# A change to a kernel

A Trainium2 kernel in Tile for eight cores. Each change is traced through the code before it is run; then its result is given, and at the end why.

## The inputs

From the reference program:

~~~python
kernel_name = 'mk_xattn_ffn_d1_seqx_r4_966a7a'
~~~

The reference program's inputs, by name, type and shape, before any split over the cores:

~~~text
x: bfloat16 [4, 512, 512]
ctx_512: bfloat16 [4, 512, 128]
L0_xattn_W: bfloat16 [1, 256]
L0_xattn_b: bfloat16 [1]
L0_ffn_gate_w: bfloat16 [16, 512]
L0_ffn_expert_gate_up: bfloat16 [16, 704, 512]
L0_ffn_expert_down: bfloat16 [16, 512, 352]
L0_ffn_shared_gate_up: bfloat16 [2816, 512]
L0_ffn_shared_down: bfloat16 [512, 1408]
L0_ffn_shared_gate_vec: bfloat16 [1, 512]
~~~

## The kernel

This version passes the check below.

~~~python
import numpy as np
import ml_dtypes
import concourse.bass as bass
from concourse import mybir
from concourse.replica_groups import get_dma_mask_from_physical, logical_to_physical_core_id
BF = mybir.dt.bfloat16
F32 = mybir.dt.float32
ALU = mybir.AluOpType
ACT = mybir.ActivationFunctionType
P = 128
H = 512
KT = 4
E = 16
I = 352
SI = 1408
C = 96
NT = 2
LIMIT = 96.5
G8 = [list(range(8))]
def input_shard_spec():
    return {
        "x": (("core_a", "core_b"), "hbm", None),
        "ctx_512": (("core_a", "core_b"), None, None),
    }
C1 = 64
C2 = 32
def _route(arm):
    rank = arm.logical % 8
    cores = [logical_to_physical_core_id(arm.logical - rank + r) for r in range(8)]
    masks = [get_dma_mask_from_physical(c, cores[0]) for c in cores]
    return rank, cores[0] % 8, masks[rank], sum(bin(m).count("1") for m in masks)
def _consts():
    p = np.arange(P)
    ident = np.eye(P)
    upper = (p[:, None] < p[None, :]).astype(np.float32)
    iota = np.broadcast_to(np.concatenate([np.arange(1, 65), -np.arange(33, 97)])[None, :], (P, P))
    sel = np.zeros((2 * E, 4, P))
    for a in range(2):
        for m in range(P):
            r = m // 16
            sel[2 * r + a, a, m] = 1
            sel[16 + 2 * r + a, 2 + a, m] = 1
    cb = np.concatenate([upper, iota], axis=1)
    cf = np.zeros((P, 9), np.float32)
    for j in range(4):
        cf[:, j] = 16 * j + (p % 16) + 1
        cf[:, 4 + j] = -(16 * (j + 2) + (p % 16) + 1)
    cf[:, 8] = -0.5
    bf = ml_dtypes.bfloat16
    return ident.astype(bf), cb.astype(bf), sel.reshape(2 * E, 4 * P).astype(bf), cf
def kernel(tc, ins, outs):
    nc = tc.nc
    x, ctx = ins["x"], ins["ctx_512"]
    W, b = ins["L0_xattn_W"], ins["L0_xattn_b"]
    gate_w, egu, edn = ins["L0_ffn_gate_w"], ins["L0_ffn_expert_gate_up"], ins["L0_ffn_expert_down"]
    sgu, sdn, svec = ins["L0_ffn_shared_gate_up"], ins["L0_ffn_shared_down"], ins["L0_ffn_shared_gate_vec"]
    id_np, cb_np, sel_np, cf_np = _consts()
    id_d = nc.inline_tensor(id_np, name="ident")
    cb_d = nc.inline_tensor(cb_np, name="cbf")
    sel_d = nc.inline_tensor(sel_np, name="sel")
    cf_d = nc.inline_tensor(cf_np, name="cf32")
    with (
        tc.sbuf_pool(name="one", bufs=1) as one,
        tc.sbuf_pool(name="wk", bufs=3) as wk,
        tc.psum_pool(name="ps", bufs=1) as ps,
    ):
        def psum(tag, bufs, dtype=F32):
            return ps.tile([P, 512 if dtype == F32 else 1024], dtype, tag=tag, bufs=bufs, name=tag)
        def gu(dtype=F32):
            return psum("gu", 4, dtype)
        def dn(dtype=F32):
            return psum("dn", 2, dtype)
        x_t = [one.tile([P, H], BF, name=f"x{t}") for t in range(NT)]
        cx = one.tile([P, 4, P], BF, name="cx")
        ident = one.tile([P, P], BF, name="ident")
        cb = one.tile([P, cb_np.shape[1]], BF, name="cb")
        cf = one.tile([P, 9], F32, name="cf")
        wij = one.tile([P, 2], BF, name="wij")
        bt = one.tile([P, 1], BF, name="bt")
        gw = one.tile([E + 1, H], BF, name="gw")
        nc.scalar.dma_start(out=cx[:], in_=ctx[0].rearrange("(n p) d -> p n d", p=P))
        nc.sync.dma_start(out=ident[:], in_=id_d[:, :])
        nc.scalar.dma_start(out=gw[:E], in_=gate_w[:, :])
        nc.sync.dma_start(out=x_t[0][:], in_=x[0, 0:P, :])
        nc.scalar.dma_start(out=gw[E:E + 1], in_=svec[:, :])
        nc.sync.dma_start(out=x_t[1][:], in_=x[0, P:2 * P, :])
        with nc.allow_non_contiguous_dma(reason="tiny column loads"):
            nc.gpsimd.dma_start(out=wij[:], in_=W[0].rearrange("(n p) -> p n", p=P))
            nc.gpsimd.dma_start(out=bt[:], in_=b[:].unsqueeze(0).to_broadcast([P, 1]))
        nc.gpsimd.dma_start(out=cf[:], in_=cf_d[:, :])
        nc.gpsimd.dma_start(out=cb[:], in_=cb_d[:, :])
        sel = one.tile([2 * E, 4, P], BF, name="sel")
        nc.gpsimd.dma_start(out=sel[:], in_=sel_d[:, :].rearrange("p (n m) -> p n m", n=4))
        upper = cb[:, 0:128]
        iota = cb[:, 128:256]
        ones = one.tile([P, P], BF, name="ones")
        nc.gpsimd.memset(ones[:], 1.0)
        sguT = one.tile([P, KT, 2 * SI], BF, name="sguT")
        sdnT = one.tile([P, SI // P, H], BF, name="sdnT")
        for lo, hi in ((0, 256), (256, 768), (768, 1408)):
            for o in (0, SI):
                nc.sync.dma_start_transpose(out=sguT[:, :, o + lo:o + hi], in_=sgu[o + lo:o + hi, :])
        eguT = [one.tile([P, KT, 2 * I], BF, name=f"eguT{a}") for a in range(2)]
        ednT = [one.tile([P, 3, H], BF, name=f"ednT{a}") for a in range(2)]
        nc.sync.dma_start_transpose(out=sdnT[:], in_=sdn[:, :])
        first = nc.sync.partition_id() * 2
        egu_rows, edn_rows = egu[:, :, :].flatten_outer_dims(), edn[:, :, :].flatten_outer_dims()
        for a in range(2):
            nc.sync.dma_start_transpose(out=eguT[a][:], in_=egu_rows[bass.ds((first + a) * (2 * I), 2 * I), :])
        for a in range(2):
            rows = bass.ds((first + a) * H, H)
            nc.sync.dma_start_transpose(out=ednT[a][:, 0:2, :], in_=edn_rows[rows, 0:256])
            nc.sync.dma_start_transpose(out=ednT[a][:, 2, :], in_=edn_rows[rows, 224:352])
        EN = mybir.EngineType
        V, G, A, T = nc.vector, nc.gpsimd, nc.scalar, nc.tensor
        def tile1(shape, dtype, name):
            return one.tile(shape, dtype, name=name)
        cxT = tile1([P, 4, P], BF, "cxT")
        wjb, wib, hb = tile1([P, P], BF, "wjb"), tile1([P, P], BF, "wib"), tile1([P, 1], F32, "hb")
        sjb, sib = tile1([P, 4], F32, "sjb"), tile1([P, NT], F32, "sib")
        thT = tile1([P, KT, 256], F32, "thT")
        th = [wk.tile([P, H], F32, name="th", bufs=2) for _ in range(NT)]
        xT = [wk.tile([P, KT, P], BF, name="xT", bufs=2) for _ in range(NT)]
        gwT, gwc = tile1([P, KT, E + 1], BF, "gwT"), tile1([P, KT, E + 1], F32, "gwc")
        gwh = tile1([P, 2, KT, E + 1], BF, "gwh")
        def pair(shape, dtype, name):
            return [one.tile(shape, dtype, name=f"{name}{t}") for t in range(NT)]
        s6 = pair([P, 6], F32, "s6")
        mv1, mv2 = pair([P, 2], F32, "mv1"), pair([P, 2], F32, "mv2")
        ve, rs1, rs2, sas = pair([P, 1], F32, "ve"), pair([P, 1], F32, "rs1"), pair([P, 1], F32, "rs2"), pair([P, 1], F32, "sas")
        lx, ls, mx = pair([P, E + 1], F32, "lx"), pair([P, E + 1], F32, "ls"), pair([P, 8], F32, "mx")
        z, hh, x1 = pair([P, H], F32, "z"), pair([P, H], BF, "hh"), pair([P, H], F32, "x1")
        mask, pw = pair([P, E], BF, "mask"), pair([P, 2 * E], BF, "pw")
        gat = pair([P, E, C1], BF, "gat")
        nb, nm, hr, ex, em = pair([P, 1], F32, "nb"), pair([P, 1], F32, "nm"), pair([P, 1], F32, "hr"), pair([P, E], F32, "ex"), pair([P, E], F32, "em")
        es, rs, sg, sb = pair([P, 1], F32, "es"), pair([P, 1], F32, "rs"), pair([P, 1], F32, "sg"), pair([P, 1], F32, "sb")
        gsig = tile1([P, NT], F32, "gsig")
        load, peak, okay = tile1([P, 3 * E], F32, "load"), tile1([P, 1], F32, "peak"), tile1([P, 1], F32, "okay")
        flag, wfull = tile1([P, 1], mybir.dt.int32, "flag"), pair([P, E], F32, "wfull")
        warm, blank = tile1([P, 1], F32, "warm"), tile1([P, P], BF, "blank")
        hT = tile1([P, KT, NT * P], BF, "hT")
        allo = [one.tile([P, 8, H], BF, name="allo0"), one.tile([P, 2, 8, 256], BF, name="allo1")]
        shm = one.tile([P, SI // P, 256], BF, name="shm")
        up = {}
        def shared_up(i, t=None):
            if i not in up:
                up[i] = gu(), gu()
            pg, pu = up[i]
            c = slice(0, 256) if t is None else slice(t * P, (t + 1) * P)
            for ptile, off in ((pg, 0), (pu, SI)):
                for k in range(KT):
                    nc.tensor.matmul(
                        ptile[:, c], lhsT=sguT[:, k, off + i * P:off + (i + 1) * P], rhs=hT[:, k, c],
                        start=(k == 0), stop=(k == KT - 1),
                    )
            if t == 0:
                return
            sg = wk.tile([P, 256], BF, name="sgs")
            nc.scalar.activation(out=sg[:], in_=pg[:, :256], func=ACT.Silu)
            nc.vector.tensor_tensor(out=shm[:, i, :], in0=pu[:, :256], in1=sg[:], op=ALU.mult)
        def bn(src, t):
            V.bn_stats(out=s6[t][:], in_=src)
        def aggr(mv, t):
            V.bn_aggr(out=mv[t][:], in_=s6[t][:])
        def veps(mv, t, eps):
            V.tensor_scalar(out=ve[t][:], in0=mv[t][:, 1:2], scalar1=eps, scalar2=None, op0=ALU.add)
        def rstd(dst, t):
            G.tensor_tensor(out=dst[t][:], in0=ve[t][:], in1=cf[:, 8:9], op=ALU.pow)
        def small(eng, out, in0, s1, s2=None, op0=ALU.mult, op1=None):
            if op1 is None:
                eng.tensor_scalar(out=out, in0=in0, scalar1=s1, scalar2=None, op0=op0)
            else:
                eng.tensor_scalar(out=out, in0=in0, scalar1=s1, scalar2=s2, op0=op0, op1=op1)
        def onehot(eng, t, q):
            eng.tensor_tensor(
                out=gat[t][:, 8 * q:8 * q + 8, :],
                in0=iota[:, t * C1:(t + 1) * C1].unsqueeze(1).to_broadcast([P, 8, C1]),
                in1=pw[t][:, 8 * q:8 * q + 8].unsqueeze(2).to_broadcast([P, 8, C1]), op=ALU.is_equal,
            )
        def four(tp, dst, eng):
            cp = eng.copy if eng is A else eng.tensor_copy
            cp(out=dst, in_=tp[:, :512].rearrange("p (k m) -> p k m", k=4))
        with tc.manual_schedule(engines={EN.PE, EN.Activation, EN.DVE, EN.Pool}):
            V.memset(warm[:], 0.0)
            V.memset(allo[1][:], 0.0)
            A.activation(out=warm[:], in_=warm[:], func=ACT.Tanh)
            V.memset(blank[:], 0.0)
            lead = gu()
            T.matmul(lead[:, :P], lhsT=blank[:], rhs=blank[:], start=True, stop=True)
            own = (nc.tensor.partition_id() % 2) * 2
            T.matmul(lead[:, P:2 * P], lhsT=blank[:], rhs=blank[:], start=True, stop=True)
            G.tensor_copy(out=wib[:], in_=wij[:, 0:1].to_broadcast([P, P]))
            small(G, hb[:], bt[:], 0.5)
            G.tensor_copy(out=wjb[:], in_=wij[:, 1:2].to_broadcast([P, P]))
            tp = gu(BF)
            for n in range(4):
                T.transpose(tp[:, n * P:(n + 1) * P], cx[:, n, :], ident[:])
            four(tp, cxT[:], V)
            bn(x_t[0][:], 0)
            cols = dn()
            for n in range(4):
                T.matmul(cols[:, n:n + 1], lhsT=cxT[:, n, :], rhs=wij[:, 1:2], start=True, stop=True)
            A.activation(out=sjb[:], in_=cols[:, :4], func=ACT.Identity, bias=hb[:], scale=0.5)
            si = psum("sc", 2)
            T.matmul(
                si[:, :256].rearrange("p (n m) -> p n m", n=2), lhsT=wib[:], rhs=cxT[:, bass.ds(own, 2), :],
                start=True, stop=True,
            )
            colt = dn()
            for t in range(NT):
                T.matmul(colt[:, t:t + 1], lhsT=cxT[:, bass.ds(own + t, 1), :], rhs=wij[:, 0:1], start=True, stop=True)
            tpg = gu(BF)
            for k in range(KT):
                T.transpose(tpg[:, k * 32:k * 32 + E + 1], gw[:, k * P:(k + 1) * P], ident[:E + 1, :E + 1])
            V.tensor_copy(out=gwT[:], in_=tpg[:, :128].rearrange("p (k e) -> p k e", k=KT)[:, :, :E + 1])
            aggr(mv1, 0)
            tpx = [gu(BF), gu(BF)]
            for k in range(KT):
                T.transpose(tpx[0][:, k * P:(k + 1) * P], x_t[0][:, k * P:(k + 1) * P], ident[:])
            gs = gu()
            for k in range(KT):
                T.matmul(gs[:, :E + 1], lhsT=ones[:], rhs=gwT[:, k, :], start=(k == 0), stop=(k == KT - 1))
            sj = psum("sc", 2)
            T.matmul(sj[:], lhsT=wjb[:], rhs=cxT[:].rearrange("p n m -> p (n m)"), start=True, stop=True)
            for k in range(KT):
                T.transpose(tpx[1][:, k * P:(k + 1) * P], x_t[1][:, k * P:(k + 1) * P], ident[:])
            for k in range(KT):
                A.activation(out=thT[:, k, :], in_=si[:, :256], func=ACT.Tanh, bias=sjb[:, k:k + 1], scale=0.5)
                if k == 0:
                    A.activation(out=sib[:], in_=colt[:, :NT], func=ACT.Identity, bias=hb[:], scale=0.5)
            for t in range(NT):
                A.activation(out=th[t][:], in_=sj[:], func=ACT.Tanh, bias=sib[:, t:t + 1], scale=0.5)
            four(tpx[0], xT[0][:], V)
            veps(mv1, 0, 1e-5)
            rstd(rs1, 0)
            V.scalar_tensor_tensor(
                out=gwc[:], in0=gs[:, :E + 1].unsqueeze(1).to_broadcast([P, KT, E + 1]), scalar=-1.0 / H,
                in1=gwT[:], op0=ALU.mult, op1=ALU.add,
            )
            bn(x_t[1][:], 1)
            V.tensor_copy(out=gwh[:, 0], in_=gwc[:])
            aggr(mv1, 1)
            V.tensor_tensor(out=gwh[:, 1], in0=gwc[:], in1=gwh[:, 0], op=ALU.subtract)
            veps(mv1, 1, 1e-5)
            rstd(rs1, 1)
            small(V, sas[0][:], rs1[0][:], 0.4 / 0.3, 1.0 / 0.3, ALU.mult, ALU.add)
            four(tpx[1], xT[1][:], A)
            lgt, lgx = [gu(), gu()], [dn(), dn()]
            for t in range(NT):
                for k in range(KT):
                    T.matmul(
                        lgt[t][:, :E + 1], lhsT=thT[:, k, t * P:(t + 1) * P], rhs=gwc[:, k, :],
                        start=(k == 0), stop=(k == KT - 1),
                    )
                for n in range(2):
                    for k in range(KT):
                        T.matmul(
                            lgx[t][:, :E + 1], lhsT=xT[t][:, k, :], rhs=gwh[:, n, k, :],
                            start=(n == 0 and k == 0), stop=(n == 1 and k == KT - 1),
                        )
            def zz(eng, t):
                eng.scalar_tensor_tensor(
                    out=z[t][:], in0=x_t[t][:], scalar=sas[t][:], in1=th[t][:], op0=ALU.mult, op1=ALU.add
                )
            def logits(t):
                V.tensor_tensor(out=ls[t][:], in0=lgt[t][:, :E + 1], in1=lx[t][:], op=ALU.add)
            def top(t):
                V.max(out=mx[t][:], in_=ls[t][:, :E])
            def choose(t):
                V.tensor_scalar(out=mask[t][:], in0=ls[t][:, :E], scalar1=mx[t][:, 3:4], scalar2=None, op0=ALU.is_ge)
            def prefix(t):
                pp = dn() if t else gu()
                T.matmul(pp[:, :E], lhsT=upper, rhs=mask[t][:], start=True, stop=True)
                return pp
            def slots(t, pp):
                V.scalar_tensor_tensor(
                    out=pw[t][:, 0:E], in0=pp[:, :E], scalar=float(-C if t else 1), in1=mask[t][:], op0=ALU.add, op1=ALU.mult
                )
            def idle(n):
                for _ in range(n):
                    T.matmul(lgx[1][:, P:2 * P], lhsT=blank[:], rhs=blank[:], start=True, stop=True)
            def norm2(t):
                A.activation(out=hh[t][:], in_=z[t][:], func=ACT.Identity, bias=nb[t][:], scale=rs2[t][:])
                tp = dn(BF) if t else gu(BF)
                for k in range(KT):
                    T.transpose(tp[:, k * P:(k + 1) * P], hh[t][:, k * P:(k + 1) * P], ident[:])
                return tp
            def expo(t):
                small(V, nm[t][:], mx[t][:, 0:1], rs2[t][:], -1.0, ALU.mult, ALU.mult)
                small(V, hr[t][:], rs2[t][:], 0.5)
                A.activation(out=ex[t][:], in_=ls[t][:, :E], func=ACT.Exp, bias=nm[t][:], scale=rs2[t][:])
                A.activation(out=sg[t][:], in_=ls[t][:, E:E + 1], func=ACT.Tanh, scale=hr[t][:])
            zz(V, 0)
            bn(z[0][:], 0)
            small(V, sas[1][:], rs1[1][:], 0.4 / 0.3, 1.0 / 0.3, ALU.mult, ALU.add)
            small(V, lx[0][:], lgx[0][:, :E + 1], sas[0][:])
            aggr(mv2, 0)
            logits(0)
            veps(mv2, 0, 1e-5 / 0.09)
            top(0)
            rstd(rs2, 0)
            choose(0)
            pp0 = prefix(0)
            zz(V, 1)
            small(V, nb[0][:], mv2[0][:, 0:1], rs2[0][:], -1.0, ALU.mult, ALU.mult)
            tph = [norm2(0), None]
            slots(0, pp0)
            bn(z[1][:], 1)
            small(V, lx[1][:], lgx[1][:, :E + 1], sas[1][:])
            aggr(mv2, 1)
            logits(1)
            veps(mv2, 1, 1e-5 / 0.09)
            rstd(rs2, 1)
            top(1)
            expo(0)
            four(tph[0], hT[:, :, 0:P], A)
            choose(1)
            onehot(V, 0, 0)
            small(V, nb[1][:], mv2[1][:, 0:1], rs2[1][:], -1.0, ALU.mult, ALU.mult)
            idle(4)
            pp1 = prefix(1)
            idle(4)
            shared_up(0, 0)
            tph[1] = norm2(1)
            slots(1, pp1)
            onehot(V, 1, 0)
            shared_up(1, 0)
            expo(1)
            A.activation(out=warm[:], in_=warm[:], func=ACT.Silu)
            idle(2)
            four(tph[1], hT[:, :, P:2 * P], V)
            onehot(V, 0, 1)
            onehot(V, 1, 1)
            cnt = dn()
            for t in range(NT):
                T.matmul(cnt[:, t * E:(t + 1) * E], lhsT=ones[:], rhs=mask[t][:], start=True, stop=True)
            small(V, load[:, 0:2 * E], cnt[:, :2 * E], C / C1)
            V.scalar_tensor_tensor(
                out=load[:, 2 * E:], in0=load[:, 0:E], scalar=C1 / C, in1=cnt[:, E:2 * E], op0=ALU.mult, op1=ALU.add
            )
            V.reduce_max(out=peak[:], in_=load[:], axis=mybir.AxisListType.X)
            small(V, okay[:], peak[:], LIMIT, None, ALU.is_le)
            small(V, flag[:], peak[:], LIMIT, None, ALU.is_gt)
            for t in range(NT):
                small(V, gsig[:, t:t + 1], sg[t][:], 0.5, 0.5, ALU.mult, ALU.add)
                V.scalar_tensor_tensor(
                    out=em[t][:], in0=ex[t][:], scalar=1.0, in1=mask[t][:], op0=ALU.mult, op1=ALU.mult, accum_out=es[t][:]
                )
            for t in range(NT):
                V.reciprocal(out=rs[t][:], in_=es[t][:])
                small(G, sb[t][:], mv1[t][:, 0:1], rs1[t][:], -0.4, ALU.mult, ALU.mult)
            for t in range(NT):
                small(V, wfull[t][:], em[t][:], rs[t][:])
                small(V, pw[t][:, E:2 * E], wfull[t][:], okay[:])
                small(G, sb[t][:], sb[t][:], 0.3, None, ALU.add)
                G.tensor_scalar(out=x1[t][:], in0=z[t][:], scalar1=0.3, scalar2=sb[t][:], op0=ALU.mult, op1=ALU.add)
        send1 = one.tile([P, 2, 8, KT, C1], BF, name="send1")
        send2 = one.tile([P, 8, KT, 2 * C2], BF, name="send2")
        recv1 = one.tile([P, 2, 8, KT, C1], BF, name="recv1")
        recv2 = one.tile([P, 8, KT, 2, C2], BF, name="recv2")
        def gather(g):
            pt = psum("sc", 2)
            q, k = divmod(g, KT)
            if q < 2:
                nc.tensor.matmul(
                    pt[:], lhsT=hh[0][:, k * P:(k + 1) * P],
                    rhs=gat[0][:, 8 * q:8 * q + 8, :].rearrange("p e c -> p (e c)"), start=True, stop=False,
                )
                nc.tensor.matmul(
                    pt[:].rearrange("p (e c) -> p e c", e=8)[:, :, C2:C1], lhsT=hh[1][:, k * P:(k + 1) * P],
                    rhs=gat[1][:, 8 * q:8 * q + 8, 0:C2], start=False, stop=True,
                )
                dst = send1[:, :, 4 * q:4 * q + 4, k, :]
            else:
                nc.tensor.matmul(
                    pt[:], lhsT=hh[1][:, k * P:(k + 1) * P], rhs=gat[1][:, :, C2:C1], start=True, stop=True,
                )
                cp = nc.vector.tensor_copy if k % 2 else nc.scalar.copy
                cp(out=send2[:, :, k, :], in_=pt[:].rearrange("p (s f) -> p s f", s=8))
                return
            cp = nc.vector.tensor_copy if k % 2 else nc.scalar.copy
            cp(out=dst, in_=pt[:].rearrange("p (s a c) -> p a s c", s=4, a=2))
        def shared_down(t):
            pd = gu() if t else dn()
            for i in range(SI // P):
                nc.tensor.matmul(
                    pd[:], lhsT=shm[:, i, t * P:(t + 1) * P], rhs=sdnT[:, i, :],
                    start=(i == 0), stop=(i == SI // P - 1),
                )
            nc.vector.scalar_tensor_tensor(
                out=x1[t][:], in0=pd[:], scalar=gsig[:, t:t + 1], in1=x1[t][:], op0=ALU.mult, op1=ALU.add
            )
        with tc.manual_schedule(engines={EN.PE}):
            for i in range(SI // P):
                if i < 6:
                    gather(2 * i)
                shared_up(i, 1 if i < 2 else None)
                if i == 6:
                    crowded = nc.values_load(flag[0:1, 0:1], min_val=0, max_val=1)
                if i < 6:
                    gather(2 * i + 1)
        def all_experts():
            room = one.tile([P, 2 * KT * SI], BF, name="room", tag="sguT")
            gu_r = room[:, 0:6 * H].rearrange("p (u n h) -> p u n h", u=2, n=3)
            dn_r = room[:, 3072:3072 + 4 * I].rearrange("p (n i) -> p n i", n=4)
            gu_T = room[:, 4480:4480 + 4 * 2 * I].rearrange("p (k i) -> p k i", k=KT)
            dn_T = room[:, 7296:7296 + 3 * H].rearrange("p (n h) -> p n h", n=3)
            hm_ = room[:, 8832:8832 + 3 * 256].rearrange("p (n t) -> p n t", n=3)
            sl_ = room[:, 9600:9856]
            with tc.For_i(0, E) as e:
                for u in range(2):
                    row = e * (2 * I) + u * I
                    nc.sync.dma_start(
                        out=gu_r[:, u, 0:2, :], in_=egu_rows[bass.ds(row, 256), :].rearrange("(n p) h -> p n h", p=P)
                    )
                    nc.sync.dma_start(out=gu_r[:96, u, 2, :], in_=egu_rows[bass.ds(row + 256, 96), :])
                nc.sync.dma_start(out=dn_r, in_=edn_rows[bass.ds(e * H, H), :].rearrange("(n p) i -> p n i", p=P))
                for u in range(2):
                    for n in range(3):
                        w = 96 if n == 2 else P
                        tp = dn(BF)
                        for k in range(KT):
                            nc.tensor.transpose(tp[:, k * P:k * P + w], gu_r[:w, u, n, k * P:(k + 1) * P], ident[:w, :w])
                        c0 = u * I + n * P
                        nc.vector.tensor_copy(
                            out=gu_T[:, :, c0:c0 + w], in_=tp[:, :512].rearrange("p (k i) -> p k i", k=KT)[:, :, :w]
                        )
                for n in range(3):
                    w = 96 if n == 2 else P
                    tp = dn(BF)
                    for m in range(4):
                        nc.tensor.transpose(tp[:w, m * P:(m + 1) * P], dn_r[:, m, n * P:n * P + w], ident[:])
                    nc.scalar.copy(out=dn_T[:w, n, :], in_=tp[:w, :512])
                for n in range(3):
                    w = 96 if n == 2 else P
                    pg, pu = dn(), dn()
                    for u, ptile in enumerate((pg, pu)):
                        for k in range(KT):
                            c0 = u * I + n * P
                            nc.tensor.matmul(
                                ptile[:w, :256], lhsT=gu_T[:, k, c0:c0 + w], rhs=hT[:, k, :],
                                start=(k == 0), stop=(k == KT - 1),
                            )
                    nc.scalar.activation(out=sl_[:w], in_=pg[:w, :256], func=ACT.Silu)
                    nc.vector.tensor_tensor(out=hm_[:w, n, :], in0=pu[:w, :256], in1=sl_[:w], op=ALU.mult)
                for t in range(NT):
                    pd = dn()
                    for n in range(3):
                        w = 96 if n == 2 else P
                        nc.tensor.matmul(
                            pd[:], lhsT=hm_[:w, n, t * P:(t + 1) * P], rhs=dn_T[:w, n, :], start=(n == 0), stop=(n == 2)
                        )
                    nc.vector.scalar_tensor_tensor(
                        out=x1[t][:], in0=pd[:], scalar=wfull[t][:, bass.ds(e, 1)], in1=x1[t][:],
                        op0=ALU.mult, op1=ALU.add,
                    )
        with tc.If(crowded > 0):
            all_experts()
        shared_down(0)
        pwT = one.tile([2 * E, NT * P], BF, name="pwT")
        tp = dn(BF)
        for t in range(NT):
            nc.tensor.transpose(tp[:2 * E, t * P:(t + 1) * P], pw[t][:], ident[:])
        nc.scalar.copy(out=pwT[:], in_=tp[:2 * E, :NT * P])
        sct = []
        for a in range(2):
            pb = dn()
            nc.tensor.matmul(pb[:, :256], lhsT=sel[:, a, :], rhs=pwT[:], start=True, stop=True)
            nc.tensor.matmul(pb[:, 256:512], lhsT=sel[:, 2 + a, :], rhs=pwT[:], start=True, stop=True)
            pbs = one.tile([P, 512], BF, name=f"pbs{a}")
            nc.scalar.copy(out=pbs[:], in_=pb[:])
            s = one.tile([P, NT, 4, P], BF, name=f"sct{a}")
            for t in range(NT):
                for j in range(4):
                    nc.vector.scalar_tensor_tensor(
                        out=s[:, t, j], in0=pbs[:, t * P:(t + 1) * P], scalar=cf[:, 4 * t + j:4 * t + j + 1],
                        in1=pbs[:, 256 + t * P:256 + (t + 1) * P], op0=ALU.is_equal, op1=ALU.mult,
                    )
            sct.append(s)
        for a in range(2):
            nc.vector.memset(ednT[a][:32, 2, :], 0.0)
        yR = [[one.tile([P, nj * H], BF, name=f"yR{p}{a}") for a in range(2)] for p, nj in enumerate((4, 2))]
        fin = [one.tile([P, H], BF, name=f"fin{t}") for t in range(NT)]
        o = outs[0][:, :, :].flatten_outer_dims().rearrange("(r t p) f -> t p r f", r=8, t=NT)
        with tc.collective(
            replica_groups=G8,
            shared_outs=[recv1[:], recv2[:], *(yR[p][a][:] for p in range(2) for a in range(2)), allo[0][:], allo[1][:]],
            sems=10,
        ) as cc:
            sem = list(cc.sems)
            for s_, (src, dst) in enumerate(
                ((send1[:, 0], recv1[:, 0]), (send1[:, 1], recv1[:, 1]), (send2[:], recv2[:]))
            ):
                dst = dst.rearrange("p r k a c -> p r (k a c)" if s_ == 2 else "p r k c -> p r (k c)")
                src = src.rearrange("p s k f -> p s (k f)")
                inc = cc.remote_dma_broadcast_einops(dst, src, remote_sem=sem[s_], rearrange="R p S f -> S p R f")
                cc.wait_inc(sem[s_], inc, acquire=[dst])
            for p, (rv, cw, nj) in enumerate(((recv1, C1, 4), (recv2, C2, 2))):
                ncol = 8 * cw
                for a in range(2):
                    hm = one.tile([P, 3, 4, 8, 16], BF, name=f"hm{p}{a}", tag=f"hm{a}")
                    y = one.tile([P, nj * H], BF, name=f"y{p}{a}", tag=f"y{a}", padded_shape=[P, 4 * H])
                    for i in range(3):
                        pg, pu = gu(), gu()
                        for u, ptile in enumerate((pg, pu)):
                            for k in range(KT):
                                c0 = u * I + (224 if i == 2 else i * P)
                                nc.tensor.matmul(
                                    ptile[:, :ncol], lhsT=eguT[a][:, k, c0:c0 + P], rhs=recv2[:, :, k, a, :] if p else recv1[:, a, :, k, :],
                                    start=(k == 0), stop=(k == KT - 1),
                                )
                        sg = wk.tile([P, ncol], BF, name=f"sge{p}")
                        nc.scalar.activation(out=sg[:], in_=pg[:, :ncol], func=ACT.Silu)
                        nc.vector.tensor_tensor(
                            out=hm[:, i, :nj].rearrange("p j s c -> p s j c"),
                            in0=pu[:, :ncol].rearrange("p (s j c) -> p s j c", s=8, j=nj),
                            in1=sg[:].rearrange("p (s j c) -> p s j c", s=8, j=nj), op=ALU.mult,
                        )
                    for j in range(nj):
                        pd = dn()
                        for i in range(3):
                            nc.tensor.matmul(
                                pd[:], lhsT=hm[:, i, j].rearrange("p s c -> p (s c)"), rhs=ednT[a][:, i, :],
                                start=(i == 0), stop=(i == 2),
                            )
                        if j == nj - 1:
                            nc.scalar.copy(out=y[:, j * H:j * H + 256], in_=pd[:, :256])
                            nc.vector.tensor_copy(out=y[:, j * H + 256:(j + 1) * H], in_=pd[:, 256:])
                        else:
                            cp = nc.vector.tensor_copy if j % 2 else nc.scalar.copy
                            cp(out=y[:, j * H:(j + 1) * H], in_=pd[:])
                    s_ = 3 + 2 * p + a
                    inc = cc.remote_dma_broadcast_einops(
                        yR[p][a][:], y[:], remote_sem=sem[s_], rearrange="R (S c) f -> S (R c) f",
                    )
                    cc.wait_inc(sem[s_], inc, acquire=[yR[p][a][:]])
                if p == 0:
                    pc = psum("sc", 2)
                    for a in range(2):
                        for j in range(4):
                            nc.tensor.matmul(
                                pc[:], lhsT=sct[a][:, 0, j], rhs=yR[0][a][:, j * H:(j + 1) * H],
                                start=(a == 0 and j == 0), stop=(a == 1 and j == 3),
                            )
                    nc.vector.tensor_tensor(out=fin[0][:], in0=pc[:], in1=x1[0][:], op=ALU.add)
                    inc = cc.remote_dma_broadcast_einops(
                        allo[0][:], fin[0][:], remote_sem=sem[7], repeat="R p f -> S p R f",
                    )
                    cc.wait_inc(sem[7], inc, acquire=[allo[0][:]])
                    nc.sync.dma_start(out=o[0], in_=allo[0][:])
                    pch = [psum("sc", 2) for _ in range(2)]
                if p == 1:
                    shared_down(1)
                for h in range(2):
                    c = slice(h * 256, (h + 1) * 256)
                    for a in range(2):
                        for j in range(2):
                            src = yR[p][a]
                            j0 = j + 2 * (1 - p)
                            nc.tensor.matmul(
                                pch[h][:, :256], lhsT=sct[a][:, 1, 2 * p + j],
                                rhs=src[:, j0 * H + h * 256:j0 * H + (h + 1) * 256],
                                start=(p == 0 and a == 0 and j == 0), stop=(p == 1 and a == 1 and j == 1),
                            )
                    if p == 0:
                        continue
                    nc.vector.tensor_tensor(out=fin[1][:, c], in0=pch[h][:, :256], in1=x1[1][:, c], op=ALU.add)
                    for arm in tc.SwitchCoreId([EN.Pool], n=128):
                        rank, pnc, mask, total = _route(arm)
                        cc.remote_dma(
                            allo[1][:, h, rank], fin[1][:, c], remote_sem=sem[8 + h], pid=pnc,
                            routing_id=arm.pa.rid, dma_engine_mask=mask,
                        )
                        if h and rank == 0:
                            cc.wait_inc(sem[8], total, acquire=[allo[1][:, 0]])
                for h in range(2):
                    if p == 0:
                        continue
                    c = slice(h * 256, (h + 1) * 256)
                    if h:
                        for arm in tc.SwitchCoreId([EN.Pool], n=128):
                            rank, pnc, mask, total = _route(arm)
                            if rank == 0:
                                cc.wait_inc(sem[9], total, acquire=[allo[1][:, 1]])
                    nc.sync.dma_start(out=o[1, :, 0:4, c], in_=allo[1][:, h, 0:4])
                    nc.scalar.dma_start(out=o[1, :, 4:8, c], in_=allo[1][:, h, 4:8])
~~~

## The check

Each version is built for the chip and then run in the instruction-level simulator with its race detector on. The run must end, and the outputs must be finite and agree with the reference within bounds. A version can fail by a data race, a semaphore race, a deadlock, NaN or inf, wrong values, a read of memory that it has not written, or a refusal by the build. The simulator fills memory that was never written with NaN and refuses most reads of bytes that still belong to an earlier tile. Tile gives a tile its slot at its first write; tiles of one tag take their slots in the order in which the code first writes them, while other ready work may be reordered; a deadlock over slots is found when the kernel is built.

## Change 1, to the kernel above

~~~diff
--- before.py
+++ after.py
@@ -97,20 +97,22 @@
         nc.gpsimd.memset(ones[:], 1.0)
         sguT = one.tile([P, KT, 2 * SI], BF, name="sguT")
         sdnT = one.tile([P, SI // P, H], BF, name="sdnT")
-        for lo, hi in ((0, 256), (256, 768), (768, 1408)):
+        eguT = [one.tile([P, KT, 2 * I], BF, name=f"eguT{a}") for a in range(2)]
+        ednT = [one.tile([P, 3, H], BF, name=f"ednT{a}") for a in range(2)]
+        edn_r = [one.tile([P, 4, I], BF, name=f"ednr{a}") for a in range(2)]
+        egu_rows, edn_rows = egu[:, :, :].flatten_outer_dims(), edn[:, :, :].flatten_outer_dims()
+        def shared_gate_up(lo, hi):
             for o in (0, SI):
                 nc.sync.dma_start_transpose(out=sguT[:, :, o + lo:o + hi], in_=sgu[o + lo:o + hi, :])
-        eguT = [one.tile([P, KT, 2 * I], BF, name=f"eguT{a}") for a in range(2)]
-        ednT = [one.tile([P, 3, H], BF, name=f"ednT{a}") for a in range(2)]
+        shared_gate_up(0, 256)
+        first = nc.sync.partition_id() * 2
+        for a in range(2):
+            nc.sync.dma_start(out=edn_r[a][:], in_=edn_rows[bass.ds((first + a) * H, H), :].rearrange("(n p) i -> p n i", p=P))
+        shared_gate_up(256, 768)
+        shared_gate_up(768, SI)
         nc.sync.dma_start_transpose(out=sdnT[:], in_=sdn[:, :])
-        first = nc.sync.partition_id() * 2
-        egu_rows, edn_rows = egu[:, :, :].flatten_outer_dims(), edn[:, :, :].flatten_outer_dims()
         for a in range(2):
             nc.sync.dma_start_transpose(out=eguT[a][:], in_=egu_rows[bass.ds((first + a) * (2 * I), 2 * I), :])
-        for a in range(2):
-            rows = bass.ds((first + a) * H, H)
-            nc.sync.dma_start_transpose(out=ednT[a][:, 0:2, :], in_=edn_rows[rows, 0:256])
-            nc.sync.dma_start_transpose(out=ednT[a][:, 2, :], in_=edn_rows[rows, 224:352])
         EN = mybir.EngineType
         V, G, A, T = nc.vector, nc.gpsimd, nc.scalar, nc.tensor
         def tile1(shape, dtype, name):
@@ -180,6 +182,12 @@
         def four(tp, dst, eng):
             cp = eng.copy if eng is A else eng.tensor_copy
             cp(out=dst, in_=tp[:, :512].rearrange("p (k m) -> p k m", k=4))
+        def down_weights(a):
+            tp = psum("sc", 2, BF)
+            for i in range(2):
+                for m in range(4):
+                    T.transpose(tp[:, (4 * i + m) * P:(4 * i + m + 1) * P], edn_r[a][:, m, i * P:(i + 1) * P], ident[:])
+            A.copy(out=ednT[a][:, 0:2, :], in_=tp[:].rearrange("p (i h) -> p i h", i=2))
         with tc.manual_schedule(engines={EN.PE, EN.Activation, EN.DVE, EN.Pool}):
             V.memset(warm[:], 0.0)
             V.memset(allo[1][:], 0.0)
@@ -247,6 +255,9 @@
             four(tpx[1], xT[1][:], A)
             lgt, lgx = [gu(), gu()], [dn(), dn()]
             for t in range(NT):
+                if t:
+                    down_weights(0)
+                    down_weights(1)
                 for k in range(KT):
                     T.matmul(
                         lgt[t][:, :E + 1], lhsT=thT[:, k, t * P:(t + 1) * P], rhs=gwc[:, k, :],
@@ -457,6 +468,12 @@
         with tc.If(crowded > 0):
             all_experts()
         shared_down(0)
+        tp = dn(BF)
+        for a in range(2):
+            for m in range(4):
+                nc.tensor.transpose(tp[:96, (4 * a + m) * P:(4 * a + m + 1) * P], edn_r[a][:, m, 256:352], ident[:])
+        for a in range(2):
+            nc.scalar.copy(out=ednT[a][:96, 2, :], in_=tp[:96, a * H:(a + 1) * H])
         pwT = one.tile([2 * E, NT * P], BF, name="pwT")
         tp = dn(BF)
         for t in range(NT):
@@ -477,8 +494,6 @@
                         in1=pbs[:, 256 + t * P:256 + (t + 1) * P], op0=ALU.is_equal, op1=ALU.mult,
                     )
             sct.append(s)
-        for a in range(2):
-            nc.vector.memset(ednT[a][:32, 2, :], 0.0)
         yR = [[one.tile([P, nj * H], BF, name=f"yR{p}{a}") for a in range(2)] for p, nj in enumerate((4, 2))]
         fin = [one.tile([P, H], BF, name=f"fin{t}") for t in range(NT)]
         o = outs[0][:, :, :].flatten_outer_dims().rearrange("(r t p) f -> t p r f", r=8, t=NT)
@@ -501,26 +516,28 @@
                     hm = one.tile([P, 3, 4, 8, 16], BF, name=f"hm{p}{a}", tag=f"hm{a}")
                     y = one.tile([P, nj * H], BF, name=f"y{p}{a}", tag=f"y{a}", padded_shape=[P, 4 * H])
                     for i in range(3):
+                        w = 96 if i == 2 else P
                         pg, pu = gu(), gu()
                         for u, ptile in enumerate((pg, pu)):
                             for k in range(KT):
-                                c0 = u * I + (224 if i == 2 else i * P)
+                                c0 = u * I + i * P
                                 nc.tensor.matmul(
-                                    ptile[:, :ncol], lhsT=eguT[a][:, k, c0:c0 + P], rhs=recv2[:, :, k, a, :] if p else recv1[:, a, :, k, :],
+                                    ptile[:w, :ncol], lhsT=eguT[a][:, k, c0:c0 + w], rhs=recv2[:, :, k, a, :] if p else recv1[:, a, :, k, :],
                                     start=(k == 0), stop=(k == KT - 1),
                                 )
                         sg = wk.tile([P, ncol], BF, name=f"sge{p}")
-                        nc.scalar.activation(out=sg[:], in_=pg[:, :ncol], func=ACT.Silu)
+                        nc.scalar.activation(out=sg[:w], in_=pg[:w, :ncol], func=ACT.Silu)
                         nc.vector.tensor_tensor(
-                            out=hm[:, i, :nj].rearrange("p j s c -> p s j c"),
-                            in0=pu[:, :ncol].rearrange("p (s j c) -> p s j c", s=8, j=nj),
-                            in1=sg[:].rearrange("p (s j c) -> p s j c", s=8, j=nj), op=ALU.mult,
+                            out=hm[:w, i, :nj].rearrange("p j s c -> p s j c"),
+                            in0=pu[:w, :ncol].rearrange("p (s j c) -> p s j c", s=8, j=nj),
+                            in1=sg[:w].rearrange("p (s j c) -> p s j c", s=8, j=nj), op=ALU.mult,
                         )
                     for j in range(nj):
                         pd = dn()
                         for i in range(3):
+                            w = 96 if i == 2 else P
                             nc.tensor.matmul(
-                                pd[:], lhsT=hm[:, i, j].rearrange("p s c -> p (s c)"), rhs=ednT[a][:, i, :],
+                                pd[:], lhsT=hm[:w, i, j].rearrange("p s c -> p (s c)"), rhs=ednT[a][:w, i, :],
                                 start=(i == 0), stop=(i == 2),
                             )
                         if j == nj - 1:
~~~

### Trace

1. Hunks in order.
 - Hunk 1: load order on `nc.sync`. New SBUF tiles `edn_r[a]` `[P, 4, I]`, filled by one plain DMA each; the four `ednT` transposing DMAs go; `first` moves up.
 - Hunk 2: helper `down_weights(a)`: one `sc` PSUM tile in BF, eight transposes, one ScalarE copy into `ednT[a][:, 0:2, :]`.
 - Hunk 3: the two calls, at `t == 1`, before `lgt[1]`.
 - Hunk 4: after `shared_down(0)`, a `dn(BF)` tile, eight 96-row transposes, two copies into `ednT[a][:96, 2, :]`.
 - Hunk 5: the memset of `ednT[a][:32, 2, :]` goes.
 - Hunk 6: the expert loop uses `w = 96` for `i == 2`, with `c0 = u * I + i * P`.

2. Names and definitions. `shared_gate_up` closes over `sguT` and `sgu`, both bound before the first call. `egu_rows` and `edn_rows` are bound before use, and `all_experts` still sees them. `first` is computed on `nc.sync` before both `edn_r` and `eguT` use it, and every user issues from `nc.sync`. The ranges (0,256), (256,768), (768,1408) still cover both halves of `sguT`. Closed.

3. Space. `edn_r` adds 2 × 4 × 352 × 2 = 5632 bytes per partition. Large residents: `sguT` 22528, `sdnT` 11264, `eguT` 11264, `ednT` 6144, `allo` 16384, sends and recvs 24576, `yR` 12288, `y` 8192, `hm` 6144, `z`/`hh`/`x1` 10240, `shm` 5632, `wk` about 12300, and the rest about 30 KB. The sum is near 177 KB before and 182 KB after. The Trainium skill puts usable SBUF at about 208 KiB per partition, so the margin is wide.

4. The new load. `edn_rows[bass.ds((first + a) * H, H), :].rearrange("(n p) i -> p n i", p=P)` takes 512 rows of 352; the destination is `[128, 4, 352]`, with partitions in dim 0 only. Row h = 128·m + p lands at `[p, m, :]`. For core 7, a = 1: (14 + 1)·512 = 7680, and 7680 + 512 = 8192 = 16·512, in bounds. A plain DMA sits among transposes on the sync queue; the transposes stay on one issuing engine, and the Trainium skill's DMA page says a transpose beside ordinary DMAs needs nothing. Closed.

5. `down_weights` layout. The tile is `[P, 1024]` BF, 2 KiB, one bank. Banks: `gu` 4 + `dn` 2 + `sc` 2 = 8, unchanged. For i = 0, m = 0 the target is columns 0:128; for i = 0, m = 3, 384:512; for i = 1, m = 0, 512:640; for i = 1, m = 3, 896:1024. Input `edn_r[a][:, m, i*P:(i+1)*P]` has partitions h and columns of the intermediate index, so the output has the intermediate index on partitions and column i·512 + 128·m + p. The copy's view `"p (i h) -> p i h"` gives `[P, 2, 512]` and `ednT[a][q, i, h] = edn[h, 128·i + q]`. That is what the removed transposing DMA of columns 0:256 placed there. Output dtype equals input dtype; each transpose has unit step and even length on a 4-byte boundary, so each element lands where addressed. ScalarE may read any dtype in PSUM. Closed.

6. Slots of `sc` in the manual section. Can the calls wait on something behind them? Order of first writes: `si`, `sj`, weight tile 0, weight tile 1, then the gathers. Tile 0 needs the slot of `si`, whose readers are the four `thT` activations. The PE has just run `lgt[0]`, which reads all k of `thT`, so those are done. Tile 1 needs `sj` (or whichever slot is next free), read by the two `th` activations, which precede the new copies on ScalarE.
 ScalarE order becomes: `thT`, `sib`, `th[0]`, `th[1]`, `four(tpx[1], xT[1][:], A)`, weight copy 0, weight copy 1, then later `norm2(0)`. `four(tpx[1])` needs the `x_t[1]` transposes, issued earlier on the PE. The copies need only the eight transposes each. No instruction waits on a later one of its partner. `gather(0)` then waits for weight copy 0, already placed earlier. Closed.

7. Does the PE wait on a DMA that depends on the PE? The `edn_r` loads sit behind `ident`, the `x_t` loads and two `sguT` transposes on sync, none of which waits on compute. Only time is affected. The interleaved groups `lgt[0]` and `lgx[0]` are finished by `t == 1`, and the transposes' banks are neither `gu` nor `dn`, so the written-bits cleared there belong to no open group. The next gather begins with `start=True`.

8. Hunk 4. For a = 0, m = 0: `tp[:96, 0:128]` from `edn_r[0][:, 0, 256:352]`; for a = 1, m = 3: columns 896:1024. Input `[128, 96]`, identity `[128, 128]`, output `[96, 128]`: legal shapes. The copies take `tp[:96, a*512:(a+1)*512]`, so `ednT[a][q, 2, h] = edn[h, 256 + q]` for q < 96.
 Can ScalarE read half a = 0 while the PE writes half a = 1 in the same bank? All eight transposes are written before both copies in the code, and Tile's tracker serialises a same-bank pair of two engines within one tensor. So copy 0 waits for all eight. Closed.

9. `dn` order in the tail: `shared_down(0)`'s `pd`, the new tile, the `pwT` tile, `pb` twice, then the expert `pd` tiles. The new tile takes the other slot or waits for a slot whose reader is an evacuation independent of it; its own copies depend only on its transposes. When `tp` is rebound for `pwT`, its copies are already traced. No cycle. The `If` body is untouched and its `dn` tiles come before.

10. The removed memset and the 96-row expert block. Before, slot 2 held columns 224:352 with rows 0:32 zeroed to remove the overlap. Now gate columns are 256:352 for u = 0 and 608:704 for u = 1, both inside 704. Rows 0:96 of `hm[:, 2]` correspond to intermediates 256..351, matching `ednT[a][:96, 2, :]`. With blocks 0 and 1 that covers 0..351 once each, so no zeroed rows are required.

11. Unwritten bytes. Rows 96:128 of `ednT[a][:, 2]`, `hm[:, 2]`, the third `sg` and the third `pg`/`pu` are not written by the new code. Readers: the activation uses `pg[:w]`, the multiply `pu[:w]` and `sg[:w]`, the down matmul `hm[:w, i, j]` and `ednT[a][:w, i, :]`, with `w` recomputed in that loop (128, 128, 96). None reads rows 96:128. For p = 1, `hm[:w, i, :2]` is written and j runs to 1. Closed by the slices.

12. Accumulation with K = 128, 128, 96 into one `pd[:]`: M = 128 and N = 512 each time, start partition 0, `start` on i = 0 only. The gate outputs with M = 96 cover exactly three quadrants and are full groups of their own. The view `"p j s c -> p s j c"` on 96 partitions keeps the shapes `[96, 8, nj, 16]` equal. Every `ednT` writer is ScalarE, and the PE read is a tracked dependency. Closed.

13. Weighing. The result is algebraically the same, and transposition through a bf16 identity moves the values unchanged. The riskiest new accesses are the `sc` tiles inside the manual order, closed by the `thT` and `th` activations preceding the copies, and the 96-row tail, closed by `hm[:w, i, j]` with `ednT[a][:w, i, :]`. No fault was found; the forecast is a pass, with remaining doubt in builder checks.

Verdict before the run: it passes the check (chance of passing: 89 in 100).

### Result

The version passed the check.

## Why change 1 passed

A near version was refused by the build:

~~~text
AssertionError: scalar_tensor_tensor: out lowers to [[1536, 128], [16, 8], [128, 4], [1, 16]], which has 3 free dimensions of more than one element; the compiler back end takes at most two besides the partition dimension (contiguous dimensions merge: slice or rearrange the operand so that they do, or issue one scalar_tensor_tensor per outer index) (the compiler back end: "ScalarTensorTensor instruction requires 2D or 3D inputs")
~~~

From that version to this one (the hunks that bear on the fault; 4 others are left out):

~~~diff
--- before.py
+++ after.py
@@ -42,10 +42,9 @@
             sel[16 + 2 * r + a, 2 + a, m] = 1
     cb = np.concatenate([upper, iota], axis=1)
-    cf = np.zeros((P, 10), np.float32)
+    cf = np.zeros((P, 9), np.float32)
     for j in range(4):
         cf[:, j] = 16 * j + (p % 16) + 1
         cf[:, 4 + j] = -(16 * (j + 2) + (p % 16) + 1)
     cf[:, 8] = -0.5
-    cf[32:, 9] = 1.0
     bf = ml_dtypes.bfloat16
     return ident.astype(bf), cb.astype(bf), sel.reshape(2 * E, 4 * P).astype(bf), cf
@@ -76,5 +75,5 @@
         ident = one.tile([P, P], BF, name="ident")
         cb = one.tile([P, cb_np.shape[1]], BF, name="cb")
-        cf = one.tile([P, 10], F32, name="cf")
+        cf = one.tile([P, 9], F32, name="cf")
         wij = one.tile([P, 2], BF, name="wij")
         bt = one.tile([P, 1], BF, name="bt")
@@ -501,28 +517,26 @@
                     y = one.tile([P, nj * H], BF, name=f"y{p}{a}", tag=f"y{a}", padded_shape=[P, 4 * H])
                     for i in range(3):
+                        w = 96 if i == 2 else P
                         pg, pu = gu(), gu()
                         for u, ptile in enumerate((pg, pu)):
                             for k in range(KT):
-                                c0 = u * I + (224 if i == 2 else i * P)
+                                c0 = u * I + i * P
                                 nc.tensor.matmul(
-                                    ptile[:, :ncol], lhsT=eguT[a][:, k, c0:c0 + P], rhs=recv2[:, :, k, a, :] if p else recv1[:, a, :, k, :],
+                                    ptile[:w, :ncol], lhsT=eguT[a][:, k, c0:c0 + w], rhs=recv2[:, :, k, a, :] if p else recv1[:, a, :, k, :],
                                     start=(k == 0), stop=(k == KT - 1),
                                 )
                         sg = wk.tile([P, ncol], BF, name=f"sge{p}")
-                        nc.scalar.activation(out=sg[:], in_=pg[:, :ncol], func=ACT.Silu)
-                        ins_ = dict(
-                            out=hm[:, i, :nj].rearrange("p j s c -> p s j c"),
-                            in0=pu[:, :ncol].rearrange("p (s j c) -> p s j c", s=8, j=nj),
-                            in1=sg[:].rearrange("p (s j c) -> p s j c", s=8, j=nj),
+                        nc.scalar.activation(out=sg[:w], in_=pg[:w, :ncol], func=ACT.Silu)
+                        nc.vector.tensor_tensor(
+                            out=hm[:w, i, :nj].rearrange("p j s c -> p s j c"),
+                            in0=pu[:w, :ncol].rearrange("p (s j c) -> p s j c", s=8, j=nj),
+                            in1=sg[:w].rearrange("p (s j c) -> p s j c", s=8, j=nj), op=ALU.mult,
                         )
-                        if i == 2:
-                            nc.vector.scalar_tensor_tensor(**ins_, scalar=cf[:, 9:10], op0=ALU.mult, op1=ALU.mult)
-                        else:
-                            nc.vector.tensor_tensor(**ins_, op=ALU.mult)
                     for j in range(nj):
                         pd = dn()
                         for i in range(3):
+                            w = 96 if i == 2 else P
                             nc.tensor.matmul(
-                                pd[:], lhsT=hm[:, i, j].rearrange("p s c -> p (s c)"), rhs=ednT[a][:, i, :],
+                                pd[:], lhsT=hm[:w, i, j].rearrange("p s c -> p (s c)"), rhs=ednT[a][:w, i, :],
                                 start=(i == 0), stop=(i == 2),
                             )
~~~

The expert block is where the change could most easily have broken. The last gate/up block now fills 96 partitions, so no reader of that block may touch rows 96:128 of `hm`, `sg`, `pg`, `pu` or `ednT[a][:, 2, :]`. The slices hold: `pg[:w, :ncol]`, `pu[:w, :ncol]`, `sg[:w]`, and, with `w` set again, `hm[:w, i, j]` against `ednT[a][:w, i, :]`. Blocks of 128, 128 and 96 cover 352 intermediates once each, so the removed memset has nothing left to cancel.

The near version kept the 224 start and multiplied block 2 by `cf[:, 9:10]`, 0 in rows 0:32, through `scalar_tensor_tensor`. Its output was `hm[:, i, :nj].rearrange("p j s c -> p s j c")`. A partition of `hm` has 3·4·8·16 = 1536 elements, so the printed `[[1536, 128], [16, 8], [128, 4], [1, 16]]` is that view at `nj` = 4: free sizes 8, 4, 16, none merging. The message allows this instruction two free dimensions besides the partitions. That rule comes from the message.

Dropping the overlap removes the need for the mask, so `tensor_tensor` writes every block. It built with the same three free dimensions, here and in the passing kernel.

On a chip. No chip run of this version is shown, and a pass in the simulator leaves that open.

The trace in hindsight. Two steps are loose: step 7 calls `lgt[0]` and `lgx[0]` interleaved, though the code ends the `lgt[0]` group before it starts `lgx[0]`, and step 6 lists `sib` after `thT`, though it is issued after the first of the four `thT` activations. Steps 10 and 11 decided it: gate columns 256:352 and 608:704, the matching `ednT` rows, and `[:w]` on every reader. Recounted, the large residents of step 3 and its `wk` estimate come to about 147 KB, and about 30 KB more gives its 177 KB. Step 6's order, `si`, `sj`, then the two weight tiles, agrees with the code, and the pass settles that no slot deadlock exists there. Step 12 checks that the shapes `[96, 8, nj, 16]` agree, but does not test whether an instruction may take three free dimensions; the build settles that for `tensor_tensor`. Step 13's open doubt about builder checks is settled too. No step rested on left-out lines.

To carry over. When a VectorE instruction on a rearranged view is swapped for `scalar_tensor_tensor`, count the free dimensions that stay unmerged: the build allows two besides the partitions. When a padded block is cut to its true rows, follow the cut through every reader.
